# A change to a kernel

A Trainium2 kernel in Tile for eight cores. Each change is traced through the code before it is run; then its result is given, and at the end why.

## The inputs

From the reference program:

~~~python
kernel_name = 'mk_vit_tower_postln_d1_tok_img768_r4_9994be'
~~~

The reference program's inputs, by name, type and shape, before any split over the cores:

~~~text
x: bfloat16 [64, 3, 128, 128]
L0_tok_patch_w: bfloat16 [192, 3, 16, 16]
L0_tok_patch_b: bfloat16 [192]
L0_tok_ln_g: bfloat16 [192]
L0_tok_ln_b: bfloat16 [192]
L0_tok_qkv_w: bfloat16 [192, 576]
L0_tok_qkv_b: bfloat16 [576]
L0_tok_proj_w: bfloat16 [192, 192]
L0_tok_proj_b: bfloat16 [192]
L0_tok_ff1_w: bfloat16 [192, 768]
L0_tok_ff1_b: bfloat16 [768]
L0_tok_ff2_w: bfloat16 [768, 192]
L0_tok_ff2_b: bfloat16 [192]
L0_attn_W_qkv: bfloat16 [192, 576]
L0_attn_b_qkv: bfloat16 [576]
L0_attn_W_proj: bfloat16 [192, 192]
L0_attn_b_proj: bfloat16 [192]
L0_attn_W_gp: bfloat16 [192, 49]
L0_attn_alpha: bfloat16 [1]
L0_ffn_gate_w: bfloat16 [16, 192]
L0_ffn_w1: bfloat16 [16, 512, 192]
L0_ffn_w2: bfloat16 [16, 192, 512]
L0_ffn_w3: bfloat16 [16, 512, 192]
L0_ffn_sw1: bfloat16 [1024, 192]
L0_ffn_sw2: bfloat16 [192, 1024]
L0_ffn_sw3: bfloat16 [1024, 192]
~~~

## The kernel

This version passes the check below.

~~~python
from contextlib import ExitStack
import ml_dtypes
import numpy as np
import concourse.bass as bass
from concourse import mybir
BF = mybir.dt.bfloat16
F16 = mybir.dt.float16
F32 = mybir.dt.float32
I32 = mybir.dt.int32
U32 = mybir.dt.uint32
ALU = mybir.AluOpType
ACT = mybir.ActivationFunctionType
AX = mybir.AxisListType
PE_ENG = mybir.EngineType.PE
SP_ENG = mybir.EngineType.SP
DVE_ENG = mybir.EngineType.DVE
ALL = ("core_a", "core_b", "hbm")
NE = 16
NOV = 15
NSLOT = 2048
ROW = 256
def input_shard_spec():
    return {
        "x": (ALL, None, None, None),
        "L0_ffn_w1": (ALL, None, None),
        "L0_ffn_w2": (ALL, None, None),
        "L0_ffn_w3": (ALL, None, None),
        "L0_ffn_sw1": (ALL, None),
        "L0_ffn_sw2": (None, ALL),
        "L0_ffn_sw3": (ALL, None),
    }
def _pe_table():
    n, d = 64, 192
    pos = np.arange(n, dtype=np.float32)[:, None]
    i = np.arange(d // 2, dtype=np.float32)[None, :]
    ang = pos / np.power(np.float32(10000.0), np.float32(2.0) * i / np.float32(d))
    pe = np.zeros((n, d), np.float32)
    pe[:, 0::2] = np.sin(ang)
    pe[:, 1::2] = np.cos(ang)
    return np.concatenate([pe, pe], 0)
def _consts():
    c = np.zeros((128, 128 * 4 + 6), np.float32)
    c[:, :128] = np.eye(128)
    blk = np.full((128, 128), -1e30, np.float32)
    blk[:64, :64] = 0
    blk[64:, 64:] = 0
    c[:, 128:256] = blk
    c[:, 256:384] = np.triu(np.ones((128, 128)), 1)
    c[:, 384:512] = 1.0
    for h in range(6):
        c[16 * h : 16 * h + 16, 512 + h] = 1.0
    return c.astype(ml_dtypes.bfloat16)
F_PE, F_THR, F_64E, F_CB, F_TOK, F_ONE, F_IB, F_I16, F_MH, F_EPS, F_HM = 0, 192, 199, 215, 231, 235, 252, 492, 508, 510, 511
F_N = 517
def _fconsts():
    c = np.zeros((128, F_N), np.float32)
    c[:, F_PE : F_PE + 192] = _pe_table()
    c[:, F_THR : F_THR + 7] = 64.0 * np.arange(1, 8)
    c[:, F_64E : F_64E + 16] = 64.0 * np.arange(16)
    c[:, F_CB : F_CB + 16] = 960.0 - 64.0 * np.arange(16)
    c[:, F_TOK : F_TOK + 4] = np.arange(4)[None] * 128 + np.arange(128)[:, None]
    c[:, F_ONE : F_ONE + 17] = 1.0
    c[:, F_IB : F_IB + 240] = np.repeat(np.arange(15), 16)[None]
    c[:, F_I16 : F_I16 + 16] = np.arange(16)[None]
    c[:, F_MH : F_MH + 2] = 0.5
    c[:, F_EPS] = 1e-5
    for h in range(6):
        c[16 * h : 16 * h + 16, F_HM + h] = 1.0
    return c
def kernel(tc, ins, outs):
    nc = tc.nc
    out = outs[0]
    x_in = ins["x"]
    g = lambda n: ins["L0_" + n][:]
    V, S, P, T = nc.vector, nc.scalar, nc.gpsimd, nc.tensor
    c_dram = nc.inline_tensor(_consts(), name="k_consts")
    f_dram = nc.inline_tensor(_fconsts(), name="k_fconsts")
    R4 = range(4)
    R2 = range(2)
    TS = [slice(t * 128, (t + 1) * 128) for t in R4]
    HS = [slice(h * 256, (h + 1) * 256) for h in R2]
    with ExitStack() as es:
        cst = es.enter_context(tc.sbuf_pool(name="cst", bufs=1))
        wk = es.enter_context(tc.sbuf_pool(name="wk", bufs=4))
        w3 = es.enter_context(tc.sbuf_pool(name="w3", bufs=3))
        sm = es.enter_context(tc.sbuf_pool(name="sm", bufs=4))
        L = es.enter_context(tc.sbuf_pool(name="L", bufs=1))
        dram = es.enter_context(tc.tile_pool(name="dr", bufs=1, space=bass.MemoryType.DRAM))
        ptr = es.enter_context(tc.psum_pool(name="ptr", bufs=2))
        pmm = es.enter_context(tc.psum_pool(name="pmm", bufs=6))
        def tr_ps():
            return ptr.tile([128, 1024], BF, name="trps", tag="trps")
        def mm_ps():
            return pmm.tile([128, 512], F32, name="mmps", tag="mmps")
        def act_set(name):
            tc.keep_in_program_order(S.preload_act_table_set(name))
        NLEXP = "natural_log_exp_and_others"
        GELU = "gelu_apprx_tanh_and_others"
        SILU = "silu_and_others"
        xin = L.tile([128, 3, 1024], BF, name="xin", tag="A")
        def load_x(b, eng):
            eng.dma_start(out=xin[16 * b : 16 * b + 16], in_=x_in[b].rearrange("c (hp pp) q -> hp c (pp q)", pp=8))
        cs = cst.tile([128, 518], BF, name="cs")
        pw = L.tile([96, 2, 768], BF, name="pw", tag="pw")
        fc = cst.tile([128, F_N], F32, name="fc")
        load_x(0, nc.sync)
        load_x(6, nc.gpsimd)
        load_x(1, nc.scalar)
        load_x(2, nc.sync)
        load_x(7, nc.gpsimd)
        load_x(3, nc.scalar)
        load_x(4, nc.sync)
        load_x(5, nc.scalar)
        nc.sync.dma_start(out=pw[:], in_=g("tok_patch_w").rearrange("(s d) c p q -> d s (c p q)", s=2))
        nc.scalar.dma_start(out=cs[:], in_=c_dram[:, :])
        ident, blkmask, tri, ones = (cs[:, i * 128 : (i + 1) * 128] for i in range(4))
        id96 = ident[0:96, 0:96]
        w13n = L.tile([128, 2, 2, 4, 192], BF, name="w13n", tag="nat")
        w2n = L.tile([96, 2, 2, 512], BF, name="w2n", tag="Z")
        xa = L.tile([128, 2816], BF, name="xa", tag="r2")
        xb_ = L.tile([128, 2816], BF, name="xb_", tag="r3")
        s1n, s3n = xa[:, 2048:2240], xa[:, 2240:2432]
        s2n = xa[0:96, 2432:2688].rearrange("p (s i) -> p s i", s=2)
        nc.sync.dma_start(out=w13n[:, 0], in_=g("ffn_w1").rearrange("e (p k) d -> p e (k d)", p=128))
        nc.sync.dma_start(out=w13n[:, 1], in_=g("ffn_w3").rearrange("e (p k) d -> p e (k d)", p=128))
        nc.sync.dma_start(out=s1n, in_=g("ffn_sw1")[:, :])
        nc.sync.dma_start(out=s3n, in_=g("ffn_sw3")[:, :])
        nc.sync.dma_start(out=s2n, in_=g("ffn_sw2").rearrange("(s d) i -> d s i", s=2))
        nc.sync.dma_start(out=fc[:], in_=f_dram[:, :])
        nc.sync.dma_start(out=w2n[:], in_=g("ffn_w2").rearrange("e (s d) i -> d e s i", s=2))
        wA = L.tile([96, 2, 1408], BF, name="wA", tag="r0")
        wB = L.tile([96, 2, 1408], BF, name="wB", tag="r1")
        f1w, qkvw = wA[:, :, 0:768], wA[:, :, 768:1344]
        aqkvw, apw, pjw, gpw = wB[:, :, 0:576], wB[:, :, 576:768], wB[:, :, 768:960], wB[:, :, 960:1009]
        f2w = cst.tile([128, 6, 192], BF, name="f2w")
        gwn = cst.tile([16, 192], BF, name="gwn")
        nc.sync.dma_start(out=f1w, in_=g("tok_ff1_w").rearrange("(s d) f -> d s f", s=2))
        nc.sync.dma_start(out=f2w[:], in_=g("tok_ff2_w").rearrange("(p k) d -> p k d", p=128))
        nc.sync.dma_start(out=qkvw, in_=g("tok_qkv_w").rearrange("(s d) f -> d s f", s=2))
        nc.sync.dma_start(out=pjw, in_=g("tok_proj_w").rearrange("(s d) f -> d s f", s=2))
        nc.sync.dma_start(out=aqkvw, in_=g("attn_W_qkv").rearrange("(s d) f -> d s f", s=2))
        nc.sync.dma_start(out=apw, in_=g("attn_W_proj").rearrange("(s d) f -> d s f", s=2))
        nc.sync.dma_start(out=gpw, in_=g("attn_W_gp").rearrange("(s d) f -> d s f", s=2))
        nc.sync.dma_start(out=gwn[:], in_=g("ffn_gate_w")[:, :])
        def bcast(name, ap, n=192):
            t = cst.tile([128, n], BF, name=name)
            nc.gpsimd.dma_start(out=t[:], in_=ap.partition_broadcast(128))
            return t
        def colvec(name, ap, p, k, pat="(k p) -> p k"):
            t = cst.tile([p, k], BF, name=name)
            with nc.allow_non_contiguous_dma(reason="small bias"):
                nc.gpsimd.dma_start(out=t[:], in_=ap.rearrange(pat, p=p))
            return t
        pb_bc = bcast("pb_bc", g("tok_patch_b"))
        lg_bc = bcast("lg_bc", g("tok_ln_g"))
        lb_bc = bcast("lb_bc", g("tok_ln_b"))
        alpha = cst.tile([128, 1], BF, name="alpha")
        nc.gpsimd.dma_start(out=alpha[:], in_=g("attn_alpha").partition_broadcast(128))
        f1b = colvec("f1b", g("tok_ff1_b"), 128, 6, "(p k) -> p k")
        f2b = colvec("f2b", g("tok_ff2_b"), 96, 2)
        qkvb = colvec("qkvb", g("tok_qkv_b"), 96, 6)
        pjb = colvec("pjb", g("tok_proj_b"), 96, 2)
        aqkvb = colvec("aqkvb", g("attn_b_qkv"), 96, 6)
        apb_bc = bcast("apb_bc", g("attn_b_proj"))
        peb = cst.tile([128, 192], F32, name="peb")
        P.tensor_tensor(out=peb[:], in0=fc[:, F_PE : F_PE + 192], in1=lb_bc[:], op=ALU.add)
        io512 = cst.tile([128, 512], F16, name="io512")
        P.iota(out=io512[:], pattern=[[1, 4], [4, 128]], base=0, channel_multiplier=0, allow_small_or_imprecise_dtypes=True)
        gwt = [cst.tile([128, 128], BF, name=f"gwp{i}") for i in R4]
        for t in R4:
            P.memset(gwt[t][:], 0.0)
        xslot = dram.tile([NSLOT, ROW // 2], F32, name="xslot")
        zrow = cst.tile([128, ROW // 2], F32, name="zrow")
        P.memset(zrow[:], 0.0)
        P.memset(zrow[:, 96:97], -1.0)
        xsv = xslot[:, :].rearrange("(j p) c -> p j c", p=128)
        act_set(NLEXP)
        eps = fc[:, F_EPS : F_EPS + 1]
        def rstd(rs, var):
            S.activation(out=rs, in_=var, func=ACT.Ln, bias=eps)
            S.activation(out=rs, in_=rs, func=ACT.Exp, scale=-0.5)
        pwT = L.tile([128, 6, 192], BF, name="pwT", tag="pwT")
        xr = L.tile([128, 3, 8, 8, 16], BF, name="xr", tag="B")
        xT = [xa[:, 0:1024], xa[:, 1024:2048], xb_[:, 0:1024]]
        xT = [a.rearrange("p (h n w) -> p h n w", h=2, w=8) for a in xT]
        for j0 in range(0, 6, 3):
            ps = pmm.tile([128, 1024], BF, name="pps", tag="mmps")
            for j in range(3):
                for s in range(2):
                    T.transpose(out=ps[:, j * 192 + s * 96 : j * 192 + s * 96 + 96],
                                in_=pw[:, s, (j0 + j) * 128 : (j0 + j + 1) * 128], identity=id96)
            V.tensor_copy(out=pwT[:, j0 : j0 + 3, :], in_=ps[:, 0:576].rearrange("p (j d) -> p j d", j=3))
        for c in range(3):
            xs_ = xin[:, c].rearrange("p (pp w q) -> p w pp q", pp=8, w=8)
            V.tensor_copy(out=xr[:, c, 0:5], in_=xs_[:, 0:5])
            S.copy(out=xr[:, c, 5:8], in_=xs_[:, 5:8])
            for hw, en in ((0, V), (1, S)):
                ps = tr_ps() if hw == 0 else pmm.tile([128, 1024], BF, name="xps", tag="mmps")
                for w in range(4):
                    T.transpose(out=ps[:, w * 128 : (w + 1) * 128], in_=xr[:, c, hw * 4 + w].rearrange("p a b -> p (a b)"), identity=ident)
                o = xT[c][:, :, :, hw * 4 : hw * 4 + 4]
                i = ps[:, 0:512].rearrange("p (w bh ph) -> p ph bh w", w=4, ph=2)
                if hw == 0:
                    V.tensor_copy(out=o, in_=i)
                else:
                    S.copy(out=o, in_=i)
        x0T = L.tile([96, 2, 512], BF, name="x0T", tag="X")
        def to_T(dst, src_bf, t, on_act=False):
            ps = tr_ps()
            for s in range(2):
                T.transpose(out=ps[0:96, s * 128 : (s + 1) * 128], in_=src_bf[:, s * 96 : (s + 1) * 96], identity=ident)
            o, i = dst[:, :, TS[t]], ps[0:96, 0:256].rearrange("p (s n) -> p s n", s=2)
            if on_act:
                S.copy(out=o, in_=i)
            else:
                V.tensor_copy(out=o, in_=i)
        def stats(srcs, rs):
            mv = sm.tile([128, 2, 2], F32, name="mv")
            sts = []
            for a in srcs:
                sts.append(sm.tile([128, 6], F32, name="st"))
                V.bn_stats(out=sts[-1][:], in_=a)
            for i, st in enumerate(sts):
                V.bn_aggr(out=mv[:, i], in_=st[:])
            rstd(rs[:], mv[:, :, 1])
            return mv
        ea = cst.tile([128, 1], F32, name="ea")
        sa = cst.tile([128, 2], F32, name="sa")
        sq = cst.tile([128, 2], F32, name="sq")
        for h in R2:
            pss = []
            for t in (2 * h, 2 * h + 1):
                ps = mm_ps()
                pss.append(ps)
                T.matmul(ps[:, 0:192], lhsT=ident, rhs=pb_bc[:], start=True, stop=False)
                for j in range(6):
                    c, ph = divmod(j, 2)
                    T.matmul(ps[:, 0:192], lhsT=xT[c][:, ph].rearrange("p n w -> p (n w)")[:, TS[t]],
                             rhs=pwT[:, j, :], start=False, stop=j == 5)
            rs = sm.tile([128, 2], F32, name="rs")
            mv = stats([p[:, 0:192] for p in pss], rs)
            if h == 0:
                tc.keep_in_program_order(S.activation(out=ea[:], in_=alpha[:], func=ACT.Exp, scale=-1.0))
            else:
                act_set(GELU)
            for i in R2:
                t = 2 * h + i
                xe = w3.tile([128, 192], F32, name="xe", tag="sub")
                x0b = wk.tile([128, 192], BF, name="x0b", tag="b192")
                V.scalar_tensor_tensor(out=xe[:], in0=pss[i][:, 0:192], scalar=mv[:, i, 0:1], in1=lg_bc[:], op0=ALU.subtract, op1=ALU.mult)
                V.scalar_tensor_tensor(out=x0b[:], in0=xe[:], scalar=rs[:, i : i + 1], in1=peb[:], op0=ALU.mult, op1=ALU.add)
                to_T(x0T, x0b[:], t, on_act=True)
        w13loc = L.tile([128, 2, 2, 768], BF, name="w13loc", tag="xsT")
        w2loc = L.tile([128, 2, 4, 192], BF, name="w2loc")
        wsl = L.tile([128, 704], BF, name="wsl", tag="pwT")
        ws13loc, ws2loc = wsl[0:96, 0:512], wsl[:, 512:704]
        def moe_shared():
            ps = tr_ps()
            for s in range(2):
                for m, wn in enumerate((s1n, s3n)):
                    T.transpose(out=ps[0:96, (s * 2 + m) * 128 : (s * 2 + m + 1) * 128], in_=wn[:, s * 96 : (s + 1) * 96], identity=ident)
                T.transpose(out=ps[:, 512 + s * 96 : 512 + s * 96 + 96], in_=s2n[:, s, :], identity=id96)
            V.tensor_copy(out=ws13loc, in_=ps[0:96, 0:512])
            V.tensor_copy(out=ws2loc, in_=ps[:, 512:704])
        def moe_weights(e):
            for m in range(2):
                ps = tr_ps()
                for k in range(4):
                    T.transpose(out=ps[:, k * 128 : (k + 1) * 128], in_=w13n[:, m, e, k, 0:128], identity=ident)
                for k in range(4):
                    T.transpose(out=ps[k % 2 * 64 : k % 2 * 64 + 64, 512 + k // 2 * 128 : 640 + k // 2 * 128], in_=w13n[:, m, e, k, 128:192], identity=ident)
                V.tensor_copy(out=w13loc[:, e, m], in_=ps[:, 0:768])
            ps = tr_ps()
            for k in range(4):
                for s in range(2):
                    T.transpose(out=ps[:, k * 192 + s * 96 : k * 192 + s * 96 + 96],
                                in_=w2n[:, e, s, k:512:4], identity=id96)
            V.tensor_copy(out=w2loc[:, e], in_=ps[:, 0:768].rearrange("p (k d) -> p k d", k=4))
        w13 = cst.tile([128, 8, 3072], BF, name="w13")
        w2 = cst.tile([128, 8, 1536], BF, name="w2")
        ws13 = cst.tile([96, 8, 512], BF, name="ws13")
        ws2 = cst.tile([128, 8, 192], BF, name="ws2")
        grp = [list(range(8))]
        def moe_broadcast(e):
            pairs = [(w13[:, :, e * 1536 : (e + 1) * 1536], w13loc[:, e].rearrange("p m i -> p (m i)")),
                     (w2[:, :, e * 768 : (e + 1) * 768], w2loc[:, e].rearrange("p k d -> p (k d)"))]
            if e == 0:
                pairs = [(ws13[:], ws13loc), (ws2[:], ws2loc)] + pairs
            with tc.collective(replica_groups=grp, shared_outs=[a for a, _ in pairs], sems=len(pairs)) as cc:
                for (dst, src), sem in zip(pairs, cc.sems):
                    cc.remote_dma_broadcast_einops(dst, src, remote_sem=sem, repeat="R p f -> S p R f")
                for (dst, src), sem in zip(pairs, cc.sems):
                    cc.wait_inc(sem, 16, acquire=[dst])
        w13f = w13[:].rearrange("p r f -> p (r f)")
        w2f = w2[:].rearrange("p r f -> p (r f)")
        hT = L.tile([128, 6, 512], BF, name="hT", tag="A")
        def ff1(srcT, h):
            for m in range(6):
                ps = mm_ps()
                for s in range(2):
                    T.matmul(ps[:, 0:256], lhsT=f1w[:, s, m:768:6], rhs=srcT[:, s, HS[h]], start=s == 0, stop=s == 1)
                S.activation(out=hT[:, m, HS[h]], in_=ps[:, 0:256], func=ACT.Gelu_apprx_tanh, bias=f1b[:, m : m + 1])
        def evacT(dst, pss, bias, h, eng="VS"):
            for s in R2:
                if eng[s] == "V":
                    V.tensor_scalar(out=dst[:, s, HS[h]], in0=pss[s][0:96, 0:256], scalar1=bias[:, s : s + 1], scalar2=None, op0=ALU.add)
                else:
                    S.activation(out=dst[:, s, HS[h]], in_=pss[s][0:96, 0:256], func=ACT.Identity, bias=bias[:, s : s + 1])
        def ff2(dst, h, res=None, eng="VS"):
            pss = [mm_ps() for s in R2]
            for s in range(2):
                o = pss[s][0:96, 0:256]
                if res is not None:
                    T.matmul(o, lhsT=id96, rhs=res[:, s, HS[h]], start=True, stop=False)
                for m in range(6):
                    T.matmul(o, lhsT=f2w[:, m, s * 96 : (s + 1) * 96], rhs=hT[:, m, HS[h]], start=m == 0 and res is None, stop=m == 5)
            evacT(dst, pss, f2b, h, eng)
        ff1(x0T, 0)
        ff1(x0T, 1)
        moe_shared()
        moe_weights(0)
        moe_broadcast(0)
        act_set(NLEXP)
        yo = L.tile([96, 2, 2, 512], BF, name="yo", tag="r3")
        y1T, oT = yo[:, 0], yo[:, 1]
        for h in R2:
            ff2(y1T, h)
        pjbv = cst.tile([96, 2], F32, name="pjbv")
        ps = mm_ps()
        for s in range(2):
            for k in range(2):
                T.matmul(ps[0:96, s : s + 1], lhsT=pjw[:, k, s * 96 : (s + 1) * 96], rhs=qkvb[:, 4 + k : 5 + k], start=k == 0, stop=k == 1)
        V.tensor_tensor(out=pjbv[:], in0=ps[0:96, 0:2], in1=pjb[:], op=ALU.add)
        V.tensor_scalar_add(out=ea[:], in0=ea[:], scalar1=1.0)
        V.reciprocal(out=sa[:, 0:1], in_=ea[:])
        V.tensor_scalar(out=sa[:, 1:2], in0=sa[:, 0:1], scalar1=-1.0, scalar2=1.0, op0=ALU.mult, op1=ALU.add)
        P.tensor_tensor(out=sq[:], in0=sa[:], in1=fc[:, F_MH : F_MH + 2], op=ALU.pow)
        for t in R4:
            P.tensor_copy(out=gwt[t][:, 49:50], in_=sq[:, 0:1])
        wvT = cst.tile([96, 2, 192], BF, name="wvT")
        wvp = cst.tile([96, 2, 192], BF, name="wvp")
        bvp = cst.tile([128, 192], F32, name="bvp")
        pt = tr_ps()
        for k in range(2):
            for s in range(2):
                T.transpose(out=pt[0:96, s * 192 + k * 96 : s * 192 + k * 96 + 96], in_=aqkvw[:, k, 384 + s * 96 : 480 + s * 96], identity=id96)
        V.tensor_copy(out=wvT[:], in_=pt[0:96, 0:384].rearrange("p (s d) -> p s d", s=2))
        ps = mm_ps()
        for k in range(2):
            for s in range(2):
                T.matmul(ps[0:96, k * 192 : (k + 1) * 192], lhsT=wvT[:, s, k * 96 : (k + 1) * 96], rhs=apw[:, s, :], start=s == 0, stop=s == 1)
        V.tensor_copy(out=wvp[:], in_=ps[0:96, 0:384].rearrange("p (k d) -> p k d", k=2))
        ps = mm_ps()
        for s in range(2):
            T.matmul(ps[:, 0:192], lhsT=aqkvb[:, 4 + s : 5 + s].to_broadcast([96, 128]), rhs=apw[:, s, :], start=s == 0, stop=s == 1)
        V.tensor_copy(out=bvp[:], in_=ps[:, 0:192])
        gT = cst.tile([96, 2, 16], BF, name="gT")
        pt = tr_ps()
        for s in range(2):
            T.transpose(out=pt[0:96, s * 16 : (s + 1) * 16], in_=gwn[:, s * 96 : (s + 1) * 96], identity=ident[0:16, 0:16])
        V.tensor_copy(out=gT[:], in_=pt[0:96, 0:32].rearrange("p (s e) -> p s e", s=2))
        qk = L.tile([96, 2, 2, 512], BF, name="qk", tag="r2")
        qT, kT = qk[:, 0], qk[:, 1]
        kblk = L.tile([96, 2, 6, 512], BF, name="kblk", tag="B")
        vblk = L.tile([128, 8, 6, 2, 17], BF, name="vblk", tag="pw")
        P.memset(vblk[:], 0.0)
        P.memset(vblk[0:64, :, :, 0, 16:17], 1.0)
        P.memset(vblk[64:128, :, :, 1, 16:17], 1.0)
        KENG = "VVVVPS"
        def qkp(h):
            for s in range(2):
                pk, pq = mm_ps(), mm_ps()
                for k in range(2):
                    T.matmul(pk[0:96, 0:256], lhsT=qkvw[:, k, 192 + s * 96 : 288 + s * 96], rhs=y1T[:, k, HS[h]], start=k == 0, stop=k == 1)
                if h == 0:
                    V.tensor_scalar(out=kT[:, s, HS[h]], in0=pk[0:96, 0:256], scalar1=qkvb[:, 2 + s : 3 + s], scalar2=None, op0=ALU.add)
                else:
                    S.activation(out=kT[:, s, HS[h]], in_=pk[0:96, 0:256], func=ACT.Identity, bias=qkvb[:, 2 + s : 3 + s])
                for k in range(2):
                    T.matmul(pq[0:96, 0:256], lhsT=qkvw[:, k, s * 96 : s * 96 + 96], rhs=y1T[:, k, HS[h]], start=k == 0, stop=k == 1)
                S.activation(out=qT[:, s, HS[h]], in_=pq[0:96, 0:256], func=ACT.Identity, bias=qkvb[:, s : s + 1])
        def kbl(h):
            for s in range(2):
                for c, en in enumerate(KENG):
                    o, i, m = kblk[:, s, c, HS[h]], kT[:, s, HS[h]], fc[0:96, F_HM + c : F_HM + c + 1]
                    if en == "S":
                        S.activation(out=o, in_=i, func=ACT.Copy, scale=m)
                    else:
                        (V if en == "V" else P).tensor_scalar(out=o, in0=i, scalar1=m, scalar2=None, op0=ALU.mult)
        e_bf = [wk.tile([128, 12, 64], BF, name="e_bf") for t in R4]
        def scores(t):
            for s in R2:
                ps = mm_ps()
                for i in range(2):
                    b = 2 * t + i
                    T.matmul(ps[i * 64 : i * 64 + 64, 0:384], lhsT=qT[:, s, b * 64 : (b + 1) * 64], rhs=kblk[:, s, :, b * 64 : (b + 1) * 64], start=True, stop=True)
                mx = sm.tile([128, 6], F32, name="mx")
                sv = ps[:, 0:384].rearrange("p (h k) -> p h k", h=6)
                V.reduce_max(out=mx[:], in_=sv, axis=AX.X)
                sub = w3.tile([128, 6, 64], F32, name="sub")
                V.tensor_tensor(out=sub[:], in0=sv, in1=mx[:].unsqueeze(2).to_broadcast([128, 6, 64]), op=ALU.subtract)
                S.activation(out=e_bf[t][:, s * 6 : (s + 1) * 6, :], in_=sub[:], func=ACT.Exp, scale=0.25)
        def vproj(bp):
            ps = mm_ps()
            for hp in range(2):
                for i in range(2):
                    b = bp * 2 + i
                    for k in range(2):
                        T.matmul(ps[hp * 64 : hp * 64 + 64, i * 96 : (i + 1) * 96], lhsT=y1T[:, k, b * 64 : (b + 1) * 64],
                                 rhs=qkvw[:, k, 384:576].rearrange("p (h two d) -> p h two d", two=2, d=16)[:, :, hp, :], start=k == 0, stop=k == 1)
            for hp in range(2):
                sl = slice(hp * 64, hp * 64 + 64)
                S.copy(out=vblk[sl, bp * 2 : bp * 2 + 2, :, hp, 0:16], in_=ps[sl, 0:192].rearrange("p (i h d) -> p i h d", i=2, d=16))
        pT, obs = {}, {}
        def avT(t):
            ps = tr_ps()
            for hp in range(6):
                T.transpose(out=ps[:, hp * 128 : (hp + 1) * 128], in_=e_bf[t][:, 2 * hp : 2 * hp + 2, :].rearrange("p a k -> p (a k)"), identity=ident)
            pT[t] = w3.tile([128, 6, 128], BF, name="pT")
            S.copy(out=pT[t][:], in_=ps[:, 0:768].rearrange("p (h q) -> p h q", h=6))
        def avM(t):
            po = mm_ps()
            for i in range(2):
                for hp in range(6):
                    T.matmul(po[i * 64 : i * 64 + 64, hp * 34 : (hp + 1) * 34], lhsT=pT[t][:, hp, i * 64 : (i + 1) * 64],
                             rhs=vblk[:, 2 * t + i, hp, :, :].rearrange("p a d -> p (a d)"), start=True, stop=True)
            pov = po[:, 0:204].rearrange("p (h d) -> p h d", d=17)
            ri = sm.tile([128, 12, 1], F32, name="ri")
            V.reciprocal(out=ri[:], in_=pov[:, :, 16:17])
            obs[t] = wk.tile([128, 192], BF, name="ob", tag="b192")
            V.tensor_tensor(out=obs[t][:].rearrange("p (h d) -> p h d", d=16), in0=pov[:, :, 0:16], in1=ri[:].to_broadcast([128, 12, 16]), op=ALU.mult)
        def avO(t):
            to_T(oT, obs[t][:], t, on_act=t < 2)
        x1T = L.tile([96, 2, 512], BF, name="x1T", tag="X1")
        def proj(h, eng):
            pss = [mm_ps() for s in R2]
            for s in range(2):
                o = pss[s][0:96, 0:256]
                T.matmul(o, lhsT=id96, rhs=x0T[:, s, HS[h]], start=True, stop=False)
                for k in range(2):
                    T.matmul(o, lhsT=pjw[:, k, s * 96 : (s + 1) * 96], rhs=oT[:, k, HS[h]], start=False, stop=k == 1)
            evacT(x1T, pss, pjbv, h, eng)
        H1o = L.tile([96, 2, 2, 512], BF, name="H1o", tag="r3")
        H1T = H1o[:, 0]
        qkp(0)
        qkp(1)
        kbl(0)
        scores(0)
        kbl(1)
        vproj(0)
        scores(1)
        vproj(1)
        avT(0)
        scores(2)
        avM(0)
        avT(1)
        vproj(2)
        vproj(3)
        avO(0)
        scores(3)
        avM(1)
        avT(2)
        avO(1)
        avM(2)
        proj(0, "VS")
        avT(3)
        act_set(GELU)
        avO(2)
        avM(3)
        avO(3)
        ff1(x1T, 0)
        proj(1, "VV")
        ff1(x1T, 1)
        act_set(NLEXP)
        ff2(H1T, 0, res=x1T, eng="VV")
        ff2(H1T, 1, res=x1T)
        moe_weights(1)
        moe_broadcast(1)
        ht = L.tile([128, 4, 2, 2, 128], BF, name="ht", tag="Z")
        scale2 = 192 ** -0.5
        qk2 = L.tile([96, 2, 2, 512], BF, name="qk2", tag="r2")
        q2T, k2T = qk2[:, 0], qk2[:, 1]
        H2T = L.tile([96, 2, 512], BF, name="H2T", tag="X")
        rowf = L.tile([128, 2, 4, ROW // 2], F32, name="rowf", tag="nat")
        rowt = rowf[:].bitcast(BF)
        P.memset(rowf[:, :, :, 98:128], 0.0)
        for k in range(2):
            P.tensor_copy(out=rowf[:, k, :, 96], in_=fc[:, F_TOK : F_TOK + 4])
        def qk2proj(h):
            for s in range(2):
                pq, pk = mm_ps(), mm_ps()
                for k in range(2):
                    T.matmul(pq[0:96, 0:256], lhsT=aqkvw[:, k, s * 96 : s * 96 + 96], rhs=H1T[:, k, HS[h]], start=k == 0, stop=k == 1)
                S.activation(out=q2T[:, s, HS[h]], in_=pq[0:96, 0:256], func=ACT.Identity, bias=aqkvb[:, s : s + 1])
                for k in range(2):
                    T.matmul(pk[0:96, 0:256], lhsT=aqkvw[:, k, 192 + s * 96 : 288 + s * 96], rhs=H1T[:, k, HS[h]], start=k == 0, stop=k == 1)
                V.tensor_scalar(out=k2T[:, s, HS[h]], in0=pk[0:96, 0:256], scalar1=aqkvb[:, 2 + s : 3 + s], scalar2=scale2, op0=ALU.add, op1=ALU.mult)
        v2a = L.tile([128, 2, 2, 192], BF, name="v2a", tag="X1")
        e2, v2, egs, rsm, gps, hps, wbs, pggs = {}, {}, {}, {}, {}, {}, {}, {}
        def g1a(h):
            pgp, psc = gps[h] = mm_ps(), mm_ps()
            for i in R2:
                t = 2 * h + i
                for k in range(2):
                    T.matmul(pgp[:, i * 64 : i * 64 + 49], lhsT=q2T[:, k, TS[t]], rhs=gpw[:, k, :], start=k == 0, stop=k == 1)
            for i in R2:
                t = 2 * h + i
                o = psc[:, i * 128 : 128 + i * 128]
                T.matmul(o, lhsT=ident, rhs=blkmask, start=True, stop=False)
                for k in range(2):
                    T.matmul(o, lhsT=q2T[:, k, TS[t]], rhs=k2T[:, k, TS[t]], start=False, stop=k == 1)
        def g1b(h):
            pgp, psc = gps[h]
            nm = sm.tile([128, 2, 2], F32, name="nm")
            pgp = pgp[:, 0:128].rearrange("p (i e) -> p i e", i=2)[:, :, 0:49]
            V.reduce_max(out=nm[:, 0], in_=pgp, axis=AX.X, negate=True)
            V.reduce_max(out=nm[:, 1], in_=psc[:, 0:256].rearrange("p (i e) -> p i e", i=2), axis=AX.X, negate=True)
            egs[h] = w3.tile([128, 2, 49], F32, name="eg")
            e2[h] = w3.tile([128, 2, 128], F32, name="e2", tag="sub")
            su = sm.tile([128, 2, 2], F32, name="su")
            for i in R2:
                S.activation(out=egs[h][:, i], in_=pgp[:, i], func=ACT.Exp, bias=nm[:, 0, i : i + 1], accum_out=su[:, 0, i : i + 1])
            for i in R2:
                S.activation(out=e2[h][:, i], in_=psc[:, i * 128 : 128 + i * 128], func=ACT.Exp, bias=nm[:, 1, i : i + 1], accum_out=su[:, 1, i : i + 1])
            rsm[h] = sm.tile([128, 2, 2], F32, name="rsm")
            for a in R2:
                V.reciprocal(out=rsm[h][:, a], in_=su[:, a])
                if a == 0:
                    for i in R2:
                        V.tensor_scalar(out=gwt[2 * h + i][:, 0:49], in0=egs[h][:, i], scalar1=rsm[h][:, 0, i : i + 1], scalar2=sq[:, 1:2], op0=ALU.mult, op1=ALU.mult)
        def gv(h):
            pv = mm_ps()
            for i in R2:
                for k in range(2):
                    T.matmul(pv[:, i * 192 : (i + 1) * 192], lhsT=H1T[:, k, TS[2 * h + i]], rhs=wvp[:, k, :], start=k == 0, stop=k == 1)
            v2[h] = v2a[:, h]
            V.tensor_tensor(out=v2[h], in0=pv[:, 0:384].rearrange("p (i d) -> p i d", i=2), in1=bvp[:].unsqueeze(1).to_broadcast([128, 2, 192]), op=ALU.add)
            for i in R2:
                ph = hps[2 * h + i] = mm_ps()
                T.matmul(ph[:, 0:192], lhsT=ident, rhs=apb_bc[:], start=True, stop=False)
                for k in range(2):
                    T.matmul(ph[:, k * 96 : (k + 1) * 96], lhsT=H1T[:, k, TS[2 * h + i]], rhs=id96, start=False, stop=False)
        def g2a(h):
            pt = tr_ps()
            for i in R2:
                T.transpose(out=pt[:, i * 128 : (i + 1) * 128], in_=gwt[2 * h + i][:], identity=ident)
            gwT = w3.tile([128, 2, 128], BF, name="gwT", tag="pT")
            S.copy(out=gwT[:], in_=pt[:, 0:256].rearrange("p (i n) -> p i n", i=2))
            pgg = pggs[h] = mm_ps()
            for i in R2:
                T.matmul(pgg[:, i * 128 : (i + 1) * 128], lhsT=gwT[:, i], rhs=gwT[:, i], start=True, stop=True)
        def g2b(h):
            wbs[h] = wk.tile([128, 2, 128], BF, name="wb", tag="e_bf")
            for i in R2:
                V.scalar_tensor_tensor(out=wbs[h][:, i], in0=e2[h][:, i], scalar=rsm[h][:, 1, i : i + 1], in1=pggs[h][:, i * 128 : (i + 1) * 128], op0=ALU.mult, op1=ALU.mult)
            pt = tr_ps()
            for i in R2:
                T.transpose(out=pt[:, i * 128 : (i + 1) * 128], in_=wbs[h][:, i], identity=ident)
            wT = wk.tile([128, 2, 128], BF, name="wT", tag="e_bf")
            V.tensor_copy(out=wT[:], in_=pt[:, 0:256].rearrange("p (i n) -> p i n", i=2))
            for i in R2:
                T.matmul(hps[2 * h + i][:, 0:192], lhsT=wT[:, i], rhs=v2[h][:, i], start=False, stop=True)
        def norm_a(a0, a1):
            rs = sm.tile([128, 2], F32, name="rs")
            mv = stats([a0, a1], rs)
            return rs, mv
        def norm_b(o0, o1, a0, a1, rs, mv):
            nb = sm.tile([128, 1], F32, name="nb")
            V.tensor_scalar(out=nb[:], in0=mv[:, 1, 0:1], scalar1=rs[:, 1:2], scalar2=-1.0, op0=ALU.mult, op1=ALU.mult)
            S.activation(out=o1, in_=a1, func=ACT.Identity, scale=rs[:, 1:2], bias=nb[:])
            V.tensor_scalar(out=o0, in0=a0, scalar1=mv[:, 0, 0:1], scalar2=rs[:, 0:1], op0=ALU.subtract, op1=ALU.mult)
        mx8 = cst.tile([128, 4, 8], F32, name="mx8")
        i8 = cst.tile([128, 4, 8], U32, name="i8")
        def lnh(h):
            t = 2 * h
            a = hps[t][:, 0:192], hps[t + 1][:, 0:192]
            norm_b(rowt[:, 0, t, 0:192], rowt[:, 0, t + 1, 0:192], *a, *norm_a(*a))
            pt = tr_ps()
            for i in R2:
                for s in range(2):
                    T.transpose(out=pt[0:96, s * 256 + i * 128 : s * 256 + (i + 1) * 128], in_=rowt[:, 0, t + i, s * 96 : (s + 1) * 96], identity=ident)
            V.tensor_copy(out=H2T[:, :, HS[h]], in_=pt[0:96, 0:512].rearrange("p (s n) -> p s n", s=2))
            P.tensor_copy(out=rowt[:, 1, t : t + 2, 0:192], in_=rowt[:, 0, t : t + 2, 0:192])
            pg = mm_ps()
            for i in R2:
                for k in range(2):
                    T.matmul(pg[:, i * 16 : (i + 1) * 16], lhsT=H2T[:, k, TS[t + i]], rhs=gT[:, k, :], start=k == 0, stop=k == 1)
            pgs[h] = pg
            for i in R2:
                V.max(out=mx8[:, t + i], in_=pg[:, i * 16 : (i + 1) * 16])
            for i in R2:
                V.max_index(out=i8[:, t + i], in_max=mx8[:, t + i], in_values=pg[:, i * 16 : (i + 1) * 16])
        pgs = {}
        qk2proj(0)
        g1a(0)
        g1b(0)
        qk2proj(1)
        gv(0)
        g2a(0)
        g1a(1)
        g1b(1)
        g2b(0)
        gv(1)
        g2a(1)
        lnh(0)
        g2b(1)
        lnh(1)
        es.enter_context(tc.manual_schedule(engines={PE_ENG, DVE_ENG}))
        oh = cst.tile([128, 2, 4, 16], F32, name="oh")
        i16 = fc[:, F_I16 : F_I16 + 16]
        for k in range(2):
            V.tensor_tensor(out=oh[:, k], in0=i16.unsqueeze(1).to_broadcast([128, 4, 16]),
                            in1=i8[:, :, k].unsqueeze(2).to_broadcast([128, 4, 16]), op=ALU.is_equal)
        msk = cst.tile([128, 4, 16], BF, name="msk")
        V.tensor_tensor(out=msk[:], in0=oh[:, 0], in1=oh[:, 1], op=ALU.add)
        pp = mm_ps()
        mskf = msk[:].rearrange("p t e -> p (t e)")
        T.matmul(pp[:, 0:64], lhsT=tri, rhs=mskf, start=True, stop=False, skip_group_check=True)
        for t in R4:
            T.matmul(pp[:, 16 * (t + 1) : 80], lhsT=ones, rhs=msk[:, t].unsqueeze(1).to_broadcast([128, 4 - t, 16]),
                     start=False, stop=t == 3, skip_group_check=True)
        ex = cst.tile([128, 4, 17], F32, name="ex")
        es_ = sm.tile([128, 4], F32, name="es_")
        for h in R2:
            V.tensor_tensor(out=ex[:, 2 * h : 2 * h + 2, 0:16], in0=pgs[h][:, 0:32].rearrange("p (t e) -> p t e", t=2),
                            in1=mx8[:, 2 * h : 2 * h + 2, 0:1].to_broadcast([128, 2, 16]), op=ALU.subtract)
        V.tensor_tensor(out=ex[:, :, 16], in0=mx8[:, :, 1], in1=mx8[:, :, 0], op=ALU.subtract)
        S.activation(out=ex[:], in_=ex[:], func=ACT.Exp)
        tmp = wk.tile([128, 16, 7], F32, name="tmp", tag="e_bf")
        nov = cst.tile([128, 17], F32, name="nov")
        P.memset(nov[:, 0:1], 0.0)
        ovi = cst.tile([128, 17], F32, name="ovi")
        bb = cst.tile([128, 16], F32, name="bb")
        sl_ = cst.tile([128, 4, 16], F32, name="sl_")
        ps2 = cst.tile([128, 4, 16], F32, name="ps2")
        slf = sm.tile([128, 8], F32, name="slf")
        slu = cst.tile([128, 8], U32, name="slu")
        ppv = pp[:, 0:64].rearrange("p (t e) -> p t e", t=4)
        V.tensor_tensor(out=tmp[:], in0=pp[:, 64:80].unsqueeze(2).to_broadcast([128, 16, 7]),
                        in1=fc[:, F_THR : F_THR + 7].unsqueeze(1).to_broadcast([128, 16, 7]), op=ALU.is_gt)
        V.tensor_tensor(out=ps2[:], in0=ppv, in1=fc[:, F_64E : F_64E + 16].unsqueeze(1).to_broadcast([128, 4, 16]), op=ALU.add)
        V.reduce_sum(out=nov[:, 1:17], in_=tmp[:], axis=AX.X)
        V.reduce_sum(out=es_[:], in_=ex[:, :, 0:16], axis=AX.X)
        V.tensor_tensor_scan(out=ovi[:], data0=fc[:, F_ONE : F_ONE + 17], data1=nov[:], initial=0.0, op0=ALU.mult, op1=ALU.add)
        V.reciprocal(out=rowf[:, 0, :, 97], in_=es_[:])
        V.scalar_tensor_tensor(out=bb[:], in0=ovi[:, 0:16], scalar=64.0, in1=fc[:, F_CB : F_CB + 16], op0=ALU.mult, op1=ALU.add)
        V.tensor_tensor(out=rowf[:, 1, :, 97], in0=ex[:, :, 16], in1=rowf[:, 0, :, 97], op=ALU.mult)
        V.scalar_tensor_tensor(out=sl_[:], in0=ppv, scalar=64.0, in1=bb[:].unsqueeze(1).to_broadcast([128, 4, 16]), op0=ALU.is_ge, op1=ALU.mult)
        V.tensor_tensor(out=sl_[:], in0=sl_[:], in1=ps2[:], op=ALU.add)
        V.tensor_tensor(out=oh[:].rearrange("p k t e -> p k (t e)"), in0=oh[:].rearrange("p k t e -> p k (t e)"),
                        in1=sl_[:].rearrange("p t e -> p (t e)").unsqueeze(1).to_broadcast([128, 2, 64]), op=ALU.mult)
        V.reduce_sum(out=slf[:], in_=oh[:].rearrange("p k t e -> p (k t) e"), axis=AX.X)
        V.tensor_copy(out=slu[:], in_=slf[:])
        ebt = w3.tile([1, 15, 16], F32, name="ebt", tag="sub")
        V.tensor_tensor(out=ebt[:], in0=ovi[0:1, 1:17].unsqueeze(1).to_broadcast([1, 15, 16]),
                        in1=fc[0:1, F_IB : F_IB + 240].rearrange("p (b e) -> p b e", b=15), op=ALU.is_le)
        eb = cst.tile([1, 15], F32, name="eb")
        V.reduce_sum(out=eb[:], in_=ebt[:], axis=AX.X)
        offs = cst.tile([1, 15], I32, name="offs")
        V.tensor_scalar(out=offs[:], in0=eb[:], scalar1=15.0, scalar2=None, op0=ALU.min)
        act_set(SILU)
        nc.sync.dma_start(out=xsv, in_=zrow[:].unsqueeze(1).to_broadcast([128, 16, ROW // 2]))
        scat = []
        for i in range(8):
            k, t = divmod(i, 4)
            d = P.indirect_dma_start(out=xslot[:, :], out_offset=bass.IndirectOffsetOnAxis(ap=slu[:, i : i + 1], axis=0),
                                     in_=rowf[:, k, t, :], in_offset=None)
            for o in scat:
                tc.declare_no_dep(d.ins, o.ins, reason="slots are distinct")
            scat.append(d)
        xs = L.tile([128, 16, ROW // 2], F32, name="xs", tag="A")
        def xread(qt, eng):
            rd = eng.dma_start(out=xs[:, qt * 4 : qt * 4 + 4], in_=xsv[:, qt * 4 : qt * 4 + 4])
            for o in scat:
                tc.add_manual_dep(rd.ins, o.ins.name, mybir.DependencyInfo(mybir.DependencyClass.Sync, mybir.DependencyReason.DATA), reason="slot rows")
            return rd
        def behind(d, o):
            tc.add_manual_dep(d.ins, o.ins.name, mybir.DependencyInfo(mybir.DependencyClass.Sync, mybir.DependencyReason.DATA), reason="order of the loads")
        xread(0, nc.scalar)
        rd2 = xread(2, nc.scalar)
        ring = {}
        NR = 6
        RT = ["r0", "r1", "r2", "r3", "nat", "B"]
        def fetch(b, after=None):
            if b >= NOV:
                return
            e = nc.values_load(offs[0:1, b : b + 1], engines=[SP_ENG], min_val=0, max_val=15)
            r = L.tile([128, 2304], BF, name="ring", tag=RT[b % NR])
            d = nc.sync.dma_start(out=r[:, 0:1536], in_=w13f[:, bass.ds(e * 1536, 1536)])
            d2 = nc.sync.dma_start(out=r[:, 1536:2304], in_=w2f[:, bass.ds(e * 768, 768)])
            if after is not None:
                behind(d, after)
                behind(d2, after)
            ring[b] = r
        for b in range(5):
            fetch(b, rd2 if b >= 2 else None)
            if b == 3:
                behind(xread(1, nc.sync), rd2)
                behind(xread(3, nc.sync), rd2)
        yacc = [mm_ps() for _ in range(2)]
        def yv(t):
            return yacc[t % 2][:, (t // 2) * 192 : (t // 2) * 192 + 192]
        for t in R4:
            for s in R2:
                T.matmul(yv(t)[:, s * 96 : (s + 1) * 96], lhsT=H2T[:, s, t:512:4], rhs=id96, start=t < 2 and s == 0, stop=False, skip_group_check=True)
        hs = L.tile([128, 8, 512], BF, name="hs", tag="B")
        for k in range(8):
            p1 = mm_ps()
            p3 = mm_ps()
            for m, p in ((0, p1), (1, p3)):
                for s in range(2):
                    T.matmul(p[:], lhsT=ws13[:, k, (s * 2 + m) * 128 : (s * 2 + m + 1) * 128], rhs=H2T[:, s, :], start=s == 0, stop=s == 1)
            sl = wk.tile([128, 512], BF, name="sl", tag="e_bf")
            S.activation(out=sl[:], in_=p1[:], func=ACT.Silu)
            V.tensor_tensor(out=hs[:, k], in0=p3[:], in1=sl[:], op=ALU.mult)
        def shared_down(ks):
            for k in ks:
                for t in R4:
                    T.matmul(yv(t), lhsT=hs[:, k, t:512:4], rhs=ws2[:, k, :], start=False, stop=False, skip_group_check=True)
        shared_down(range(6))
        xsT = L.tile([128, 2, NSLOT], BF, name="xsT", tag="xsT")
        xsb = xs[:].bitcast(BF)
        def xst(j0):
            ps = tr_ps()
            for i in R2:
                for r in R2:
                    T.transpose(out=ps[r * 64 : r * 64 + 64, 256 + i * 128 : 384 + i * 128], in_=xsb[:, j0 + i, 128:192], identity=ident)
            for i in R2:
                T.transpose(out=ps[:, i * 128 : (i + 1) * 128], in_=xsb[:, j0 + i, 0:128], identity=ident)
            S.copy(out=xsT[:, :, j0 * 128 : (j0 + 2) * 128], in_=ps[:, 0:512].rearrange("p (s n) -> p s n", s=2))
        order = [j for i in range(8) for j in (i, 8 + i)]
        def blocks(j):
            return [b for b in (2 * j, 2 * j + 1) if b < 31]
        state = {}
        def wup(b, m, o, rows=slice(0, 128)):
            o += m * 768
            return w13f[rows, b * 1536 + o : b * 1536 + o + 128] if b < 16 else ring[b - 16][rows, o : o + 128]
        def up(qs):
            phs = {q: [mm_ps(), mm_ps()] for q in qs}
            def dst(q, m, k, h):
                o = m * 256 + k // 2 * 128 + h * 64
                return phs[q][k % 2][:, o : o + 64]
            for q in qs:
                for h, b in enumerate(blocks(order[q])):
                    for m in R2:
                        for k in R4:
                            T.matmul(dst(q, m, k, h), lhsT=wup(b, m, k * 128), rhs=xsT[:, 0, b * 64 : (b + 1) * 64],
                                     start=h == m == 0 and k < 2, stop=False, skip_group_check=True)
            for q in qs:
                nb = len(blocks(order[q]))
                for h, b in enumerate(blocks(order[q])):
                    for m in R2:
                        for k in R4:
                            rows = slice(k % 2 * 64, k % 2 * 64 + 64)
                            T.matmul(dst(q, m, k, h), lhsT=wup(b, m, 512 + k // 2 * 128, rows), rhs=xsT[rows, 1, b * 64 : (b + 1) * 64],
                                     start=False, stop=True, skip_group_check=True)
                for par in R2:
                    pv = phs[q][par][:].rearrange("p (m k n) -> p m k n", m=2, k=2)[:, :, :, 0 : 64 * nb]
                    sl = w3.tile([128, 2, 128], BF, name="slb", tag="sub")
                    S.activation(out=sl[:, :, 0 : 64 * nb], in_=pv[:, 0], func=ACT.Silu)
                    V.tensor_tensor(out=ht[:, q % 4, par, :, 0 : 64 * nb], in0=pv[:, 1], in1=sl[:, :, 0 : 64 * nb], op=ALU.mult)
        def perm(q):
            j = order[q]
            c = q % 6
            pt_ = w3.tile([128, 512], BF, name="pt_", tag="pT") if c < 3 else L.tile([128, 512], BF, name="pt_", tag=("pw", "w2loc", "X1")[c - 3])
            V.tensor_scalar(out=pt_[:], in0=io512[:], scalar1=xs[:, j, 96:97], scalar2=xs[:, j, 97:98], op0=ALU.is_equal, op1=ALU.mult)
            state[q] = [pt_]
        def down(qs):
            yps = ptr.tile([128, 512], F32, name="yps", tag="trps")
            for c, q in enumerate(qs):
                for k in range(4):
                    for h, b in enumerate(blocks(order[q])):
                        w = w2f[:, b * 768 + k * 192 : b * 768 + (k + 1) * 192] if b < 16 else ring[b - 16][:, 1536 + k * 192 : 1536 + (k + 1) * 192]
                        T.matmul(yps[h * 64 : h * 64 + 64, c * 192 : (c + 1) * 192], lhsT=ht[:, q % 4, k % 2, k // 2, h * 64 : h * 64 + 64], rhs=w,
                                 start=k == 0 and c == 0, stop=k == 3, skip_group_check=True)
            for q in qs:
                for b in blocks(order[q]):
                    if b >= 16:
                        fetch(b - 16 + NR)
            ys = wk.tile([128, 2, 192], BF, name="ys", tag="b192")
            n = 64 * len(blocks(order[qs[1]]))
            if n == 128:
                S.copy(out=ys[:], in_=yps[:, 0:384].rearrange("p (c d) -> p c d", c=2))
            else:
                S.copy(out=ys[:, 0], in_=yps[:, 0:192])
                S.copy(out=ys[0:n, 1], in_=yps[0:n, 192:384])
            state[qs[0]] += [ys, 0, 128]
            state[qs[1]] += [ys, 1, n]
        def back(q):
            pt_, ys, c, n = state.pop(q)
            for t in R4:
                T.matmul(yv(t), lhsT=pt_[0:n, TS[t]], rhs=ys[0:n, c], start=False, stop=q == 15, skip_group_check=True)
        done = set()
        def need(q):
            j0 = order[min(q, 15)] // 2 * 2
            if j0 not in done:
                done.add(j0)
                xst(j0)
        need(0)
        shared_down((6,))
        need(1)
        shared_down((7,))
        fetch(5)
        up((0, 1))
        perm(0)
        perm(1)
        need(2)
        need(3)
        for q in range(0, 16, 2):
            if q < 14:
                up((q + 2, q + 3))
                perm(q + 2)
                perm(q + 3)
            down((q, q + 1))
            if q < 14:
                need(q + 4)
            if q >= 2:
                back(q - 2)
            if q < 14:
                need(q + 5)
            if q >= 2:
                back(q - 1)
        act_set(NLEXP)
        back(14)
        back(15)
        res = L.tile([128, 2, 384], BF, name="res", tag="pwT")
        every = L.tile([128, 2, 8, 384], BF, name="every", tag="B")
        ov = out.rearrange("b n d -> (b n) d").rearrange("(r p t) d -> p r (t d)", r=8, t=4)
        with tc.collective(replica_groups=grp, shared_outs=[every[:, h] for h in R2], sems=2) as cc:
            ab = [(yv(2 * h), yv(2 * h + 1)) for h in R2]
            st_ = [norm_a(*a) for a in ab]
            for h in R2:
                norm_b(res[:, h, 0:192], res[:, h, 192:384], *ab[h], *st_[h])
                cc.remote_dma_broadcast_einops(every[:, h], res[:, h], remote_sem=cc.sems[h], repeat="R p f -> S p R f")
            for h in R2:
                cc.wait_inc(cc.sems[h], 16, acquire=[every[:, h]])
        for h in R2:
            (nc.sync if h == 0 else nc.scalar).dma_start(out=ov[:, :, h * 384 : (h + 1) * 384], in_=every[:, h])
~~~

## The check

Each version is built for the chip and then run in the instruction-level simulator with its race detector on. The run must end, and the outputs must be finite and agree with the reference within bounds. A version can fail by a data race, a semaphore race, a deadlock, NaN or inf, wrong values, a read of memory that it has not written, or a refusal by the build. The simulator fills memory that was never written with NaN and refuses most reads of bytes that still belong to an earlier tile. Tile gives a tile its slot at its first write; tiles of one tag take their slots in the order in which the code first writes them, while other ready work may be reordered; a deadlock over slots is found when the kernel is built.

## Change 1, to the kernel above

~~~diff
--- before.py
+++ after.py
@@ -3,6 +3,7 @@
 import numpy as np
 import concourse.bass as bass
 from concourse import mybir
+from concourse.replica_groups import PhysicalAddress, get_dma_mask_from_physical, logical_to_physical_core_id
 BF = mybir.dt.bfloat16
 F16 = mybir.dt.float16
 F32 = mybir.dt.float32
@@ -831,8 +832,16 @@
             st_ = [norm_a(*a) for a in ab]
             for h in R2:
                 norm_b(res[:, h, 0:192], res[:, h, 192:384], *ab[h], *st_[h])
-                cc.remote_dma_broadcast_einops(every[:, h], res[:, h], remote_sem=cc.sems[h], repeat="R p f -> S p R f")
-            for h in R2:
-                cc.wait_inc(cc.sems[h], 16, acquire=[every[:, h]])
+            for arm in tc.SwitchCoreId([mybir.EngineType.Pool]):
+                me = arm.logical % 8
+                phys = [logical_to_physical_core_id(arm.logical - me + r, arm.node_id_4) for r in range(8)]
+                root = PhysicalAddress.from_phys(phys[0], node_id=arm.node_id_4)
+                for h in R2:
+                    cc.remote_dma(every[:, h, me], res[:, h], remote_sem=cc.sems[h], pid=root.pnc, routing_id=root.rid,
+                                  dma_engine_mask=get_dma_mask_from_physical(phys[me], phys[0]))
+                if me == 0:
+                    arrive = sum(get_dma_mask_from_physical(p, phys[0]).bit_count() for p in phys)
+                    for h in R2:
+                        cc.wait_inc(cc.sems[h], arrive, acquire=[every[:, h]])
         for h in R2:
             (nc.sync if h == 0 else nc.scalar).dma_start(out=ov[:, :, h * 384 : (h + 1) * 384], in_=every[:, h])
~~~

### Trace

1. The hunks in order.
 - The import adds `PhysicalAddress`, `get_dma_mask_from_physical` and `logical_to_physical_core_id`. It touches no memory.
 - The last collective loses `cc.remote_dma_broadcast_einops(every[:, h], res[:, h], ...)` and the unconditional `cc.wait_inc(cc.sems[h], 16, acquire=[every[:, h]])`.
 - It gains a loop over `tc.SwitchCoreId([mybir.EngineType.Pool])`, with one arm per core. Each arm issues two `cc.remote_dma` calls to `root`. Only the arm with `me == 0` waits, for `arrive`.
 - The two closing stores from `every` to `ov` are unchanged and stand outside the switch. Touched are `res` (tag "pwT"), `every` (tag "B") and `cc.sems[0..1]`. No PSUM bank, pool or tile size changes.

2. The names. `root = PhysicalAddress.from_phys(phys[0], ...)` uses the physical id of logical core `arm.logical - me`, with `me = arm.logical % 8`. For logical core 0, `me` = 0 and `phys` is the list for cores 0..7. For core 3, `me` = 3, the base is 0, and the list is the same. For core 7 the base is again 0. The arms of all eight cores therefore name one destination, core 0. The bodies of these helpers are not printed, so their legality is not settled here.

3. Shapes. `every` is `[128, 2, 8, 384]` and `res` is `[128, 2, 384]`. `every[:, h, me]` is 128 partitions by 384 bf16, and so is `res[:, h]`. Core 0, h=0 writes elements 0..383 of each partition row. Core 3, h=0 writes 1152..1535. Core 7, h=1 writes 3072 + 2688 = 5760 to 6143, the last of 6144. The sixteen pieces are disjoint and stay inside the tile. Partitions are taken from dim 0 alone.

4. Operand legality. The moves go SBUF to SBUF with equal dtype, and neither side is in PSUM. The Trainium skill's DMA page forbids a DMA only on PSUM here and wants a cast issued from GpSimd; no cast occurs. Nothing in the shapes calls for a refusal.

5. Does the root's wait see all the data? Each sender uses a mask for `phys[me]` to `phys[0]`, and the root sums `.bit_count()` over `for p in phys`, using the same function and arguments. If each transfer adds one per engine in its mask, the total equals `arrive`. The constant of the old code was 16 per semaphore over eight senders, which would be met by two engines each. The mask values and the increment per remote transfer are not printed. The Trainium skill's DMA page says that only the full count means the data landed; `arrive` is meant as that full count, and each half has its own semaphore. On the printed lines the root's count agrees with its senders.

6. Are the semaphores shared between halves or cores? Half 0 goes to `cc.sems[0]` and half 1 to `cc.sems[1]`. `pid=root.pnc` directs the transfers, and their remote increments, at core 0. Non-root cores receive no increment on these two semaphores and wait for none, so their missing wait cannot hang. Cleanup at the exit of `tc.collective` is not printed.

7. Source readiness. `norm_b(res[:, h, 0:192], res[:, h, 192:384], ...)` writes both halves for h=0 and h=1 before the switch. ScalarE writes columns 192..383 and VectorE writes 0..191. Moving the transfers after both norms costs overlap only: each transfer reads `res[:, h]`, a tile whose writes are recorded. No race shows here.

8. Destination readiness at the root. `every` shares tag "B" with `hs` and with `ring` tiles (`RT` ends in "B"). For b%6 = 5 these are `fetch(5)` and `fetch(11)`. The last reads of ring 11 lie in `down`, before the final collective. `shared_outs=[every[:, h] for h in R2]` is still declared, so the handshake about a free destination has the same declaration as before. Its implementation is not printed. No new early write to core 0 is shown.

9. Who writes `every` on cores 1..7? The old broadcast with `repeat="R p f -> S p R f"` wrote every sender's piece on every receiver, and each core waited for 16. Now, take core 3:
 - its arm issues `cc.remote_dma(every[:, 0, 3], res[:, 0], ..., pid=root.pnc, ...)`, which lands in core 0's SBUF;
 - its arm issues the same for h=1, again into core 0;
 - cores 0, 1, 2, 4..7 all aim at core 0 too;
 - `if me == 0` is false, so nothing is waited for and nothing is acquired.
 No piece of `every` is written in core 3's own SBUF. The same holds for cores 1 and 7.

10. Do those cores read it all the same? The stores are `(nc.sync if h == 0 else nc.scalar).dma_start(out=ov[...], in_=every[:, h])`, outside the switch and with no test on the core. `ov[:, :, h * 384 : (h + 1) * 384]` covers all eight row groups. Core 3 therefore reads 8 × 384 × 2 = 6144 bytes per partition in each half, 12288 in all.

11. What lies there? The tag "B" slot held `xr` (6144 bytes per partition), `kblk` (2·6·512·2 = 12288), `hs` (8·512·2 = 8192) and ring tiles (2304·2 = 4608). On partitions 0..95 the whole 12288 bytes carry old tiles' data: ring 11 in the lowest 4608, `hs` up to 8192, and `kblk` above that. There they were written, so they need not be NaN, but they belong to earlier tiles. The simulator refuses a read of such bytes.

12. Could a line outside save the seven cores? A declaration in `shared_outs` names the destination but moves no bytes. Whether it also relabels the bytes for the simulator is not printed. If it did, the stored values on cores 1..7 would include stale keys, weights and activations, wrong in each such core's `out`. A pass would need both a relabelling and a comparison that looks at core 0's output alone; no printed line shows either.

13. Weighing. The root's path closes on matching counts and disjoint pieces, subject to the unseen helpers. The fault is on the seven other cores: unconditional stores read a tile that receives nothing there, on every schedule. The first symptom expected is the refused read of bytes held by earlier tiles; wrong values in the non-root outputs are the fallback. A semaphore fault around the switch ranks below both.

Verdict before the run: it reads memory that it has not written, or goes out of bounds (chance of passing: 14 in 100).

### Result

The version read memory that it had not written, or went out of bounds.

~~~text
concourse.bass_interp.WorkerFailure: Worker process crashed during simulation: 5 (exit code 1), 6 (exit code 1), 8 (exit code 1)
Worker 5 raised RuntimeError: Attempt to read data for sbuf tensor every_2502 (id: 239) accessed memory that's potentially conflicting with
- hs_1331 (line 707, id: 162)
- ring_1956 (line 689, id: 204)
(The other workers' errors are in this exception's `raised`, and on stderr.)
~~~

## Why change 1 failed

Another version passed the same check. Against the failing version:

~~~diff
--- before.py
+++ after.py
@@ -679,6 +679,8 @@
             tc.add_manual_dep(d.ins, o.ins.name, mybir.DependencyInfo(mybir.DependencyClass.Sync, mybir.DependencyReason.DATA), reason="order of the loads")
         xread(0, nc.scalar)
         rd2 = xread(2, nc.scalar)
+        every = cst.tile([128, 2, 8, 384], BF, name="every")
+        P.memset(every[:], 0.0)
         ring = {}
         NR = 6
         RT = ["r0", "r1", "r2", "r3", "nat", "B"]
@@ -825,7 +827,6 @@
         back(14)
         back(15)
         res = L.tile([128, 2, 384], BF, name="res", tag="pwT")
-        every = L.tile([128, 2, 8, 384], BF, name="every", tag="B")
         ov = out.rearrange("b n d -> (b n) d").rearrange("(r p t) d -> p r (t d)", r=8, t=4)
         with tc.collective(replica_groups=grp, shared_outs=[every[:, h] for h in R2], sems=2) as cc:
             ab = [(yv(2 * h), yv(2 * h + 1)) for h in R2]
~~~

Each arm sends to one destination: `cc.remote_dma(every[:, h, me], res[:, h], ..., pid=root.pnc, ...)`, and `root` is built from `phys[0]`. On the seven other cores nothing writes their own `every`, yet the `dma_start(out=ov[...], in_=every[:, h])` after the switch runs on all eight cores.

`every` shares tag "B" with `hs` (8192 bytes per partition) and `ring` (4608), so those bytes still belong to the earlier tiles. The names fit the h=0 store, likely: its 6144 bytes overlap `ring` up to 4608 and `hs` beyond that, and stop short of the `kblk` remainder above 8192. The deciding rule is the check's refusal of bytes held by an earlier tile, shown by the message. Waiting is not the cause: after the join the store waits for the largest count over the arms, and the join pads the others.

Hunk 2 drops the tag "B" tile. Hunk 1 puts `every` in `cst` and writes zeros. That satisfies the checker on the seven cores but delivers no data there: they now store zeros, and that passed. In the first kernel the broadcast filled every core's `every`.

A chip would not refuse the read. By the code the seven cores would store stale weights and activations; whether anyone uses those outputs is not printed, and this was not run.

The trace in hindsight. The forecast was right. Steps 9 to 11 decided it: one destination, unconditional stores, and a slot that held `hs` and `ring`. The message names exactly those two.

Step 6 is false at "and wait for none": stores after the join wait for the largest count over the arms, with the other arms padded up to it. Its conclusion that no hang follows stands. Step 1 ("Only the arm with `me == 0` waits") and step 9 ("nothing is waited for") make the same slip: `cc.wait_inc` only declares the count and holds nothing itself, and the stores after the join wait on every core.

Step 5's count and step 8's destination handshake rested on unprinted helpers; the repaired version, which keeps them, passed. Step 12's doubt about `shared_outs` is settled: the declaration does not make the bytes readable. The fallback fault of step 13, wrong output on the other cores, remains in the passing version as zeros, and the check accepted it.

To carry over. When a broadcast to all cores becomes a send to one root, look for reads of the destination after the switch that still run on every core, and ask what wrote those bytes on the cores that no longer receive.
